# A change to a kernel

A Trainium2 kernel in Tile for eight cores. Each change is traced through the code before it is run; then its result is given, and at the end why.

## The inputs

From the reference program:

~~~python
kernel_name = 'mk_conv_seq_d1_conv_nchw128_a1e073'
_drawn_inputs = setup_float32
def setup_float32(seed: int = 0):
    np.random.seed(seed)
    _w = jnp.asarray
    def _rec_inputs():
        import jax
        import jax.numpy as jnp
        _gk = jax.random.key(0)
        x = -0.000125 + 0.9999 * jax.random.normal(jax.random.fold_in(_gk, 1), (4, 128, 128, 512), jnp.float32)
        return x
    x = _rec_inputs()
    def _L0_conv_setup():
        import jax, jax.numpy as jnp
        import numpy as np
        EPS = 1e-06
        KH, KW = (3, 3)
        def _rmsnorm2d(x, g):
            ms = jnp.mean(jnp.square(x), axis=1, keepdims=True)
            return x * jax.lax.rsqrt(ms + EPS) * g[None, :, None, None]
        key = jax.random.key(0)
        ks = jax.random.split(key, 5)
        B, C, F, T = (4, 128, 128, 512)
        H = 2 * C
        x = jax.random.normal(ks[0], (B, C, F, T), dtype=jnp.float32)
        g_norm = jnp.ones((C,), dtype=jnp.float32)
        w_in = jax.random.normal(ks[1], (2 * H, C), dtype=jnp.float32) * 0.05
        b_in = jnp.zeros((2 * H,), dtype=jnp.float32)
        w_dw = jax.random.normal(ks[2], (H, 1, KH, KW), dtype=jnp.float32) * 0.1
        b_dw = jnp.zeros((H,), dtype=jnp.float32)
        w_out = jax.random.normal(ks[3], (C, H), dtype=jnp.float32) * 0.05
        b_out = jnp.zeros((C,), dtype=jnp.float32)
        return {'x': x, 'g_norm': g_norm, 'w_in': w_in, 'b_in': b_in, 'w_dw': w_dw, 'b_dw': b_dw, 'w_out': w_out, 'b_out': b_out}
    _L0_conv_all = _L0_conv_setup()
    _L0_conv_in = {k: v for k, v in _L0_conv_all.items() if k in ('g_norm', 'w_in', 'b_in', 'w_dw', 'b_dw', 'w_out', 'b_out', )}
    del _L0_conv_all
    return {
        "x": x,
        "L0_conv_g_norm": _L0_conv_in["g_norm"],
        "L0_conv_w_in": _L0_conv_in["w_in"],
        "L0_conv_b_in": _L0_conv_in["b_in"],
        "L0_conv_w_dw": _L0_conv_in["w_dw"],
        "L0_conv_b_dw": _L0_conv_in["b_dw"],
        "L0_conv_w_out": _L0_conv_in["w_out"],
        "L0_conv_b_out": _L0_conv_in["b_out"],
    }
def setup_float32(seed=0):
    import zlib
    import numpy as np
    out = dict(_drawn_inputs(seed))
    spreads = {'L0_conv_g_norm': (1.0, 0.6),
     'L0_conv_b_in': (0.0, 0.8),
     'L0_conv_b_dw': (0.0, 0.1),
     'L0_conv_b_out': (0.0, 0.1)}
    factors = {}
    for name, (base, spread) in spreads.items():
        noise = np.random.default_rng([zlib.crc32(name.encode()), seed]).standard_normal(out[name].shape)
        drawn = base * np.exp(spread * noise) if base else spread * noise
        out[name] = jnp.asarray(drawn.astype(out[name].dtype))
    for name, factor in factors.items():
        out[name] = (out[name] * factor).astype(out[name].dtype)
    return out
def setup_inputs():
    return {k: jnp.asarray(v).astype(jnp.bfloat16) for k, v in setup_float32(0).items()}
~~~

## The kernel

This version passes the check below.

~~~python
import numpy as np
import concourse.bass as bass
from concourse import mybir
from concourse.libnrt import (
    PhysicalAddress,
    get_dma_mask_from_physical,
    logical_to_physical_core_id,
)
BF = mybir.dt.bfloat16
F32 = mybir.dt.float32
ACT = mybir.ActivationFunctionType
ALU = mybir.AluOpType
POOL = mybir.EngineType.Pool
C = 128
T = 512
TP = T + 2
ROWS = 64
G = 4
NCH = ROWS // G
EPS = 1e-6
GROUPS = [list(range(8))]
LAND = 6
ARMS = 512
SEQ = """
square:2 c2:-1 a0:0 b1:0 moments:2 flip:1
c3:-1 spread:1 a1:0 b2:0
c0:0 project:-1 a2:0 b3:0
c1:0 a3:0 b0:1
"""
def input_shard_spec():
    return {"x": (("core_a", "core_b"), None, None, None)}
def _masks_table():
    t = np.zeros((2, 128, 2), np.float32)
    par = (np.arange(128) // 32) % 2
    t[:] = 1.0
    t[0, par == 0, 0] = 0.0
    t[1, par == 1, 1] = 0.0
    return t
def _constant_loads(nc, const, work, ins):
    K, R = {}, {}
    def raw(name, shape, dtype=BF):
        R[name] = work.tile(shape, dtype, name=name)
        return R[name]
    sel = np.zeros((128, 32), np.float32)
    sel[np.arange(128), np.arange(128) % 32] = 1.0
    tables = np.concatenate([np.eye(128, dtype=np.float32), sel[:, 0:4], 0.5 * sel], axis=1)
    nc.scalar.dma_start(raw("tables", [128, 164], F32)[:], nc.inline_tensor(tables, name="tables_d")[:, :])
    nc.scalar.dma_start(
        raw("win_raw", [128, 4, 128])[:], ins["L0_conv_w_in"][:, :].rearrange("(k p) c -> p k c", p=128)
    )
    nc.scalar.dma_start(raw("g16", [128, 1])[:], ins["L0_conv_g_norm"][:].rearrange("(p o) -> p o", o=1))
    raw("bin16", [128, 2, 4])
    bin_v = ins["L0_conv_b_in"][:].rearrange("(s m i c) -> i c s m", s=2, m=4, i=2)
    raw("dw16", [128, 4, 9])
    dw_v = ins["L0_conv_w_dw"][:, :, :, :].rearrange("(m i c) o h w -> i c m (o h w)", m=4, i=2)
    for i in range(2):
        for par in range(2):
            p0 = 64 * i + 32 * par
            for half in range(2):
                nc.gpsimd.dma_start(R["bin16"][p0 : p0 + 32, half, :], bin_v[i, :, half, :])
    for i in range(2):
        for par in range(2):
            p0 = 64 * i + 32 * par
            nc.scalar.dma_start(R["dw16"][p0 : p0 + 32, :, :], dw_v[i])
    nc.scalar.dma_start(raw("wout_raw", [128, 256])[:], ins["L0_conv_w_out"][:, :])
    raw("bdw16", [128, 8])
    for q in range(4):
        nc.gpsimd.dma_start(R["bdw16"][32 * q : 32 * q + 32, :], ins["L0_conv_b_dw"][:].rearrange("(g p) -> p g", p=32))
    nc.gpsimd.dma_start(raw("bo16", [128, 1])[:], ins["L0_conv_b_out"][:].rearrange("(p o) -> p o", o=1))
    return K, R
def _norm_constants(nc, const, work, K):
    K["ones"] = const.tile([128, 1], BF, name="ones")
    nc.vector.memset(K["ones"][:], 1.0 / 128.0)
    K["mhalf"] = const.tile([128, 16], F32, name="mhalf")
    nc.vector.memset(K["mhalf"][:], -0.5)
    warm = work.tile([128, 1], F32, name="warm")
    nc.scalar.activation(warm[:], K["mhalf"][:, 0:1], ACT.Silu)
def _gate_constants(nc, const, work, psum, K, R):
    K["eye"] = const.tile([128, 128], BF, name="eye")
    nc.vector.tensor_copy(K["eye"][:], R["tables"][:, 0:128])
    K["pick"] = const.tile([128, 4, 128], BF, name="pick")
    nc.vector.tensor_copy(K["pick"][:], R["tables"][:, 128:132].unsqueeze(2).to_broadcast([128, 4, 128]))
    g = work.tile([128, 1], F32, name="g")
    nc.vector.tensor_copy(g[:], R["g16"][:])
    K["win"] = const.tile([128, 512], BF, name="win")
    for k in range(4):
        tp = psum.tile([128, 128], BF, name="tp", tag="b")
        nc.tensor.transpose(tp[:], R["win_raw"][:, k, :], K["eye"][:])
        nc.vector.tensor_scalar(K["win"][:, 128 * k : 128 * k + 128], tp[:], g[:, 0:1], None, ALU.mult)
    K["b_in"] = const.tile([128, 2, 4], F32, name="b_in")
    nc.vector.tensor_copy(K["b_in"][:, 0, :], R["bin16"][:, 0, :])
    nc.vector.tensor_scalar(K["b_in"][:, 1, :], R["bin16"][:, 1, :], 0.5, None, ALU.mult)
def _conv_constants(nc, const, work, K, R):
    wsel = work.tile([128, 4, 2, 3, 2], BF, name="wsel")
    nc.vector.memset(wsel[:], 0.0)
    for i in range(2):
        for par in range(2):
            p0 = 64 * i + 32 * par
            for ab in range(2):
                for q in range(2):
                    kf = 2 * ab + par - q
                    if 0 <= kf <= 2:
                        nc.vector.tensor_copy(
                            wsel[p0 : p0 + 32, :, ab, :, q], R["dw16"][p0 : p0 + 32, :, 3 * kf : 3 * kf + 3]
                        )
    K["taps"] = const.tile([128, 4, 2, 3, 64], BF, name="taps")
    nc.vector.tensor_tensor(
        K["taps"][:].rearrange("p m a t (q c) -> p (m a t q) c", q=2),
        R["tables"][:, 132:164].unsqueeze(1).to_broadcast([128, 48, 32]),
        wsel[:].rearrange("p m a t q -> p (m a t q)").unsqueeze(2).to_broadcast([128, 48, 32]),
        ALU.mult,
    )
    K["b_dw"] = const.tile([128, 8], F32, name="b_dw")
    nc.vector.tensor_copy(K["b_dw"][:], R["bdw16"][:])
def _project_constants(nc, const, work, psum, K, R):
    wrep = work.tile([128, 8, 4, 32], BF, name="wrep")
    for q in range(4):
        nc.vector.tensor_copy(wrep[:, :, q, :], R["wout_raw"][:].rearrange("p (g c) -> p g c", g=8))
    K["wout"] = const.tile([128, 8, 128], BF, name="wout")
    for k in range(8):
        tp = psum.tile([128, 128], BF, name="tp", tag="b")
        nc.tensor.transpose(tp[:], wrep[:, k, :, :].rearrange("p q c -> p (q c)"), K["eye"][:])
        nc.scalar.copy(K["wout"][:, k, :], tp[:])
    K["b_out"] = const.tile([128, 1], F32, name="b_out")
    nc.vector.tensor_copy(K["b_out"][:], R["bo16"][:])
def kernel(tc, ins, outs):
    nc = tc.nc
    x, out = ins["x"], outs[0]
    out_v = out[:, :, :, :].rearrange("b c (h f) t -> c b h (f t)", h=2)
    pid_sp = nc.sync.partition_id()
    half = nc.sync.snap(pid_sp % 2)
    masks_d = nc.inline_tensor(_masks_table(), name="mask_table")
    xv = x[:, :, :, :].rearrange("b c f t -> (b c) f t")
    with (
        tc.sbuf_pool(name="const", bufs=1) as const,
        tc.sbuf_pool(name="setup", bufs=1) as work,
        tc.sbuf_pool(name="land", bufs=1) as landp,
        tc.sbuf_pool(name="xin", bufs=6) as xin,
        tc.sbuf_pool(name="sqp", bufs=1) as sqp,
        tc.sbuf_pool(name="xnp", bufs=2) as xnp,
        tc.sbuf_pool(name="sig", bufs=2) as sig,
        tc.sbuf_pool(name="thp", bufs=3) as thp,
        tc.sbuf_pool(name="yp", bufs=3) as ypool,
        tc.sbuf_pool(name="zp", bufs=7) as zpool,
        tc.sbuf_pool(name="ob", bufs=4) as obp,
        tc.psum_pool(name="ps", bufs=4) as psum,
    ):
        duo = lambda name: psum.tile([128, 2, T], F32, name=name, tag="b")
        K, R = _constant_loads(nc, const, work, ins)
        masks = const.tile([128, 2], F32, name="masks")
        r4s = [const.tile([128, 4, 32], BF, name=f"r4_{s}") for s in range(2)]
        for t in r4s:
            nc.gpsimd.memset(t[:], 0.0)
        land = [landp.tile([128, 7, 2 * T], BF, name=f"land{s}") for s in range(LAND)]
        _norm_constants(nc, const, work, K)
        xs, sqs, ts, xns, ys, zs, ths = {}, {}, {}, {}, {}, {}, {}
        last = NCH - 1
        h0 = lambda k: 1 if k < 0 else 0
        def load(k):
            xg = xs[k] = xin.tile([128, G, T], BF, name="xg")
            if k < 0:
                nc.sync.dma_start(xg[:, 2:3, :], xv[:, bass.ds(half * 63, 1), :])
                nc.sync.dma_start(xg[:, 3:4, :], xv[:, bass.ds(half * 64, 1), :])
            elif k < NCH - 1:
                nc.sync.dma_start(xg[:], xv[:, bass.ds(half * 64 + 4 * k + 1, 4), :])
            else:
                nc.sync.dma_start(xg[:, 0:3, :], xv[:, bass.ds(half * 64 + 4 * k + 1, 3), :])
                nc.sync.dma_start(xg[:, 3:4, :], xv[:, bass.ds(half * 63 + 64, 1), :])
        def square(k):
            sq = sqs[k] = sqp.tile([128, G, T], BF, name="sq")
            r0 = 2 * h0(k)
            nc.vector.tensor_tensor(sq[:, r0:, :], xs[k][:, r0:, :], xs[k][:, r0:, :], ALU.mult)
        def flip(k):
            rt = duo("rt")[:, 0, 0:128]
            nc.tensor.matmul(rt, r4s[k % 2][:].rearrange("p r q -> p (r q)"), K["eye"][:], start=True, stop=True)
            t = ts[k] = sig.tile([128, 128], BF, name="rts")
            nc.scalar.copy(t[:], rt)
        def moments(k):
            ms = duo("ms")[:, 0, 0 : 4 * G]
            sq = sqs.pop(k)
            r0 = 2 * h0(k)
            for r in range(r0, 4):
                for q in range(4):
                    j = 4 * r + q
                    nc.tensor.matmul(ms[:, j : j + 1], sq[:, r, 128 * q : 128 * q + 128], K["ones"][:], start=True, stop=True)
            mse = sig.tile([128, 4 * G], F32, name="mse")
            nc.vector.tensor_scalar(mse[:, 4 * r0 :], ms[:, 4 * r0 :], EPS, None, ALU.add)
            nc.gpsimd.tensor_tensor(
                r4s[k % 2][:, r0:, 0:4], mse[:, 4 * r0 :].rearrange("p (r q) -> p r q", q=4),
                K["mhalf"][:, 4 * r0 :].rearrange("p (r q) -> p r q", q=4), ALU.pow,
            )
        def spread(k):
            t = ts.pop(k)
            hs = range(h0(k), 2)
            ps = {h: duo("ps") for h in hs}
            for q in range(4):
                for h in hs:
                    for j in range(2):
                        r = 2 * h + j
                        nc.tensor.matmul(
                            ps[h][:, j, 128 * q : 128 * q + 128], K["pick"][32 * r : 32 * r + 32, q, :],
                            t[32 * r : 32 * r + 32, :], start=True, stop=True, tile_position=(32 * r, 0),
                        )
            xn = xns[k] = xnp.tile([128, G, T], BF, name="xn")
            for h in hs:
                nc.vector.tensor_tensor(xn[:, 2 * h : 2 * h + 2, :], xs[k][:, 2 * h : 2 * h + 2, :], ps[h][:], ALU.mult)
        def gate_matmuls(p, k, m, s):
            xn = xns[k]
            for pair in range(h0(k), 2):
                for i in range(2):
                    for par in range(2):
                        o = 64 * i + 32 * par
                        c0 = 256 * s + 64 * m + 32 * i
                        nc.tensor.matmul(
                            p[o : o + 32, pair, :], K["win"][:, c0 : c0 + 32], xn[:, 2 * pair + par, :],
                            start=True, stop=True, tile_position=(0, o),
                        )
        def gate_b(k, m):
            if m == 0:
                ys[k] = ypool.tile([128, 4, 2, TP], BF, name="y")
                nc.gpsimd.memset(ys[k][:, :, :, 0:2], 0.0)
            p0 = h0(k)
            p = duo("pb")
            gate_matmuls(p, k, m, 1)
            th = ths[k, m] = thp.tile([128, 2, T], F32, name="th")
            nc.scalar.activation(th[:, p0:, :], p[:, p0:, :], ACT.Tanh, bias=K["b_in"][:, 1, m : m + 1], scale=0.5)
            nc.vector.tensor_scalar(th[:, p0:, :], th[:, p0:, :], 1.0, None, ALU.add)
        def gate_a(k, m):
            y, p0 = ys[k], h0(k)
            p = duo("pa")
            gate_matmuls(p, k, m, 0)
            th = ths.pop((k, m))
            nc.vector.scalar_tensor_tensor(
                y[:, m, p0:, 2:TP], p[:, p0:, :], K["b_in"][:, 0, m : m + 1], th[:, p0:, :], ALU.add, ALU.mult
            )
            edge = 0 if k < 0 else 1 if k == last else None
            if edge is not None:
                nc.vector.tensor_scalar(y[:, m, 1, 2:TP], y[:, m, 1, 2:TP], masks[:, edge : edge + 1], None, ALU.mult)
        def conv(k, m):
            yp, yc = ys[k - 1], ys[k]
            cs = duo("cs")
            for ab in range(2):
                for kt in range(3):
                    for j in range(2):
                        src = yp[:, m, 1] if j + ab == 0 else yc[:, m, j + ab - 1]
                        for i in range(2):
                            nc.tensor.matmul(
                                cs[64 * j : 64 * j + 64, i, :], K["taps"][64 * i : 64 * i + 64, m, ab, kt, :],
                                src[64 * i : 64 * i + 64, kt : kt + T],
                                start=(ab == 0 and kt == 0), stop=(ab == 1 and kt == 2), tile_position=(64 * i, 64 * j),
                            )
            z = zs[k, m] = zpool.tile([128, 2, T], BF, name="z")
            for i in range(2):
                g = 2 * m + i
                nc.scalar.activation(z[:, i, :], cs[:, i, :], ACT.Silu, bias=K["b_dw"][:, g : g + 1])
        def project(k):
            os_ = [duo(f"o{h}") for h in range(2)]
            for g in range(8):
                z = zs[k, g // 2]
                for r in range(4):
                    nc.tensor.matmul(
                        os_[r // 2][:, r % 2, :], K["wout"][32 * r : 32 * r + 32, g, :], z[32 * r : 32 * r + 32, g % 2, :],
                        start=(g == 0), stop=(g == 7), tile_position=(32 * r, 0),
                    )
            obs = [obp.tile([128, 2, T], BF, name="ob") for h in range(2)]
            shifted = lambda r: xs[k - 1][:, 3, :] if r == 0 else xs[k][:, r - 1, :]
            for h in range(2):
                ob = obs[h]
                if k >= last - 1:
                    for j in range(2):
                        nc.vector.scalar_tensor_tensor(
                            ob[:, j, :], os_[h][:, j, :], K["b_out"][:, 0:1], shifted(2 * h + j), ALU.add, ALU.add
                        )
                    continue
                nc.scalar.activation(ob[:], os_[h][:], ACT.Identity, bias=K["b_out"][:, 0:1])
                if h == 0:
                    for j in range(2):
                        nc.gpsimd.tensor_tensor(ob[:, j, :], ob[:, j, :], shifted(j), ALU.add)
                else:
                    nc.gpsimd.tensor_tensor(ob[:], ob[:], xs[k][:, 1:3, :], ALU.add)
            if k < last:
                return [(4 * k + 2 * h, obs[h][:]) for h in range(2)]
            return [(4 * k + r, obs[r // 2][:, r % 2 : r % 2 + 1, :]) for r in range(4)]
        pieces = [0]
        def exchange(k, parts):
            bufs = []
            for _, ob in parts:
                bufs.append(land[pieces[0] % LAND][:, :, 0 : ob.shape[1] * T])
                pieces[0] += 1
            with tc.collective(
                replica_groups=GROUPS, shared_outs=bufs, sems=len(parts), stream=("s", k % 2), alternate_barrier_sems=True
            ) as cc:
                for arm in tc.SwitchCoreId([POOL], n=ARMS):
                    rank = arm.logical % 8
                    base = arm.logical - rank
                    phys = [logical_to_physical_core_id(base + r, arm.node_id_4, trn_type="TRN2") for r in range(8)]
                    if rank:
                        dst = PhysicalAddress.from_phys(phys[0], node_id=arm.node_id_4)
                        for (_, ob), buf, sem in zip(parts, bufs, cc.sems):
                            cc.remote_dma(
                                buf[:, rank - 1, :], ob.rearrange("p r t -> p (r t)"),
                                remote_sem=sem, pid=dst.pnc, routing_id=dst.rid,
                                dma_engine_mask=get_dma_mask_from_physical(phys[rank], phys[0]),
                            )
                    else:
                        total = sum(bin(get_dma_mask_from_physical(phys[r], phys[0])).count("1") for r in range(1, 8))
                        cc.wait_entry_barrier(synchronizes=bufs)
                        for buf, sem in zip(bufs, cc.sems):
                            cc.wait_inc(sem, total, acquire=[buf])
            with tc.If(pid_sp == 0):
                for f, ob in parts:
                    nc.sync.dma_start(out_v[:, 0, 0, f * T : (f + ob.shape[1]) * T], ob.rearrange("p r t -> p (r t)"))
                for (f, ob), buf in zip(parts, bufs):
                    f0, f1 = f * T, (f + ob.shape[1]) * T
                    nc.sync.dma_start(out_v[:, 0, 1, f0:f1], buf[:, 0, :])
                    for b in range(1, 4):
                        nc.sync.dma_start(out_v[:, b, :, f0:f1], buf[:, 2 * b - 1 : 2 * b + 1, :])
        for k in range(-1, 1):
            load(k)
        nc.sync.dma_start(
            masks[:], masks_d[:, :, :].rearrange("h p m -> (h p) m")[bass.ds(half * 128, 128), :]
        )
        load(1)
        with tc.manual_schedule(engines={mybir.EngineType.PE, mybir.EngineType.Activation, mybir.EngineType.DVE}):
            for j in range(-3, NCH + 1):
                if 2 <= j + 3 <= last:
                    load(j + 3)
                for op in SEQ.split():
                    name, ch = op.split(":")
                    k = j + int(ch)
                    if not (0 if name[0] == "c" or name == "project" else -1) <= k <= last:
                        continue
                    if name == "square":
                        square(k)
                    elif name == "moments":
                        moments(k)
                        if k == -1:
                            _gate_constants(nc, const, work, psum, K, R)
                    elif name == "flip":
                        flip(k)
                    elif name == "spread":
                        spread(k)
                    elif name[0] == "b":
                        gate_b(k, int(name[1]))
                    elif name[0] == "a":
                        gate_a(k, int(name[1]))
                        if k == -1 and name == "a1":
                            _conv_constants(nc, const, work, K, R)
                        if k == 0 and name == "a1":
                            _project_constants(nc, const, work, psum, K, R)
                    elif name[0] == "c":
                        conv(k, int(name[1]))
                    elif name == "project":
                        exchange(k, project(k))
~~~

## The check

Each version is built for the chip and then run in the instruction-level simulator with its race detector on. The run must end, and the outputs must be finite and agree with the reference within bounds. A version can fail by a data race, a semaphore race, a deadlock, NaN or inf, wrong values, a read of memory that it has not written, or a refusal by the build. The simulator fills memory that was never written with NaN and refuses most reads of bytes that still belong to an earlier tile. Tile gives a tile its slot at its first write; tiles of one tag take their slots in the order in which the code first writes them, while other ready work may be reordered; a deadlock over slots is found when the kernel is built.

## Change 1, to the kernel above

~~~diff
--- before.py
+++ after.py
@@ -22,9 +22,9 @@
 LAND = 6
 ARMS = 512
 SEQ = """
-square:2 c2:-1 a0:0 b1:0 moments:2 flip:1
-c3:-1 spread:1 a1:0 b2:0
-c0:0 project:-1 a2:0 b3:0
+c2:-1 a0:0 b1:0 flip:1
+c3:-1 sp0:1 a1:0 b2:0 moments:2
+c0:0 sp1:1 project:-1 a2:0 b3:0 square:3
 c1:0 a3:0 b0:1
 """
 def input_shard_spec():
@@ -53,20 +53,20 @@
     bin_v = ins["L0_conv_b_in"][:].rearrange("(s m i c) -> i c s m", s=2, m=4, i=2)
     raw("dw16", [128, 4, 9])
     dw_v = ins["L0_conv_w_dw"][:, :, :, :].rearrange("(m i c) o h w -> i c m (o h w)", m=4, i=2)
-    for i in range(2):
-        for par in range(2):
-            p0 = 64 * i + 32 * par
-            for half in range(2):
-                nc.gpsimd.dma_start(R["bin16"][p0 : p0 + 32, half, :], bin_v[i, :, half, :])
-    for i in range(2):
-        for par in range(2):
-            p0 = 64 * i + 32 * par
-            nc.scalar.dma_start(R["dw16"][p0 : p0 + 32, :, :], dw_v[i])
-    nc.scalar.dma_start(raw("wout_raw", [128, 256])[:], ins["L0_conv_w_out"][:, :])
+    blocks = [(i, 64 * i + 32 * par) for i in range(2) for par in range(2)]
+    for i, p0 in blocks:
+        nc.scalar.dma_start(R["bin16"][p0 : p0 + 32, :, :].rearrange("p s m -> p (s m)"), bin_v[i])
+    raw("wout_raw", [128, 256])
     raw("bdw16", [128, 8])
-    for q in range(4):
-        nc.gpsimd.dma_start(R["bdw16"][32 * q : 32 * q + 32, :], ins["L0_conv_b_dw"][:].rearrange("(g p) -> p g", p=32))
-    nc.gpsimd.dma_start(raw("bo16", [128, 1])[:], ins["L0_conv_b_out"][:].rearrange("(p o) -> p o", o=1))
+    raw("bo16", [128, 1])
+    def late():
+        for i, p0 in blocks:
+            nc.sync.dma_start(R["dw16"][p0 : p0 + 32, :, :], dw_v[i])
+        for q in range(4):
+            nc.sync.dma_start(R["bdw16"][32 * q : 32 * q + 32, :], ins["L0_conv_b_dw"][:].rearrange("(g p) -> p g", p=32))
+        nc.sync.dma_start(R["wout_raw"][:], ins["L0_conv_w_out"][:, :])
+        nc.sync.dma_start(R["bo16"][:], ins["L0_conv_b_out"][:].rearrange("(p o) -> p o", o=1))
+    R["late"] = late
     return K, R
 def _norm_constants(nc, const, work, K):
     K["ones"] = const.tile([128, 1], BF, name="ones")
@@ -189,21 +189,21 @@
                 r4s[k % 2][:, r0:, 0:4], mse[:, 4 * r0 :].rearrange("p (r q) -> p r q", q=4),
                 K["mhalf"][:, 4 * r0 :].rearrange("p (r q) -> p r q", q=4), ALU.pow,
             )
-        def spread(k):
-            t = ts.pop(k)
-            hs = range(h0(k), 2)
-            ps = {h: duo("ps") for h in hs}
+        def spread(k, h):
+            if h < h0(k):
+                return
+            t = ts[k]
+            ps = duo("ps")
             for q in range(4):
-                for h in hs:
-                    for j in range(2):
-                        r = 2 * h + j
-                        nc.tensor.matmul(
-                            ps[h][:, j, 128 * q : 128 * q + 128], K["pick"][32 * r : 32 * r + 32, q, :],
-                            t[32 * r : 32 * r + 32, :], start=True, stop=True, tile_position=(32 * r, 0),
-                        )
-            xn = xns[k] = xnp.tile([128, G, T], BF, name="xn")
-            for h in hs:
-                nc.vector.tensor_tensor(xn[:, 2 * h : 2 * h + 2, :], xs[k][:, 2 * h : 2 * h + 2, :], ps[h][:], ALU.mult)
+                for j in range(2):
+                    r = 2 * h + j
+                    nc.tensor.matmul(
+                        ps[:, j, 128 * q : 128 * q + 128], K["pick"][32 * r : 32 * r + 32, q, :],
+                        t[32 * r : 32 * r + 32, :], start=True, stop=True, tile_position=(32 * r, 0),
+                    )
+            if k not in xns:
+                xns[k] = xnp.tile([128, G, T], BF, name="xn")
+            nc.vector.tensor_tensor(xns[k][:, 2 * h : 2 * h + 2, :], xs[k][:, 2 * h : 2 * h + 2, :], ps[:], ALU.mult)
         def gate_matmuls(p, k, m, s):
             xn = xns[k]
             for pair in range(h0(k), 2):
@@ -313,42 +313,52 @@
                 for (f, ob), buf in zip(parts, bufs):
                     f0, f1 = f * T, (f + ob.shape[1]) * T
                     nc.sync.dma_start(out_v[:, 0, 1, f0:f1], buf[:, 0, :])
-                    for b in range(1, 4):
-                        nc.sync.dma_start(out_v[:, b, :, f0:f1], buf[:, 2 * b - 1 : 2 * b + 1, :])
+                    nc.sync.dma_start(out_v[:, 1:4, :, f0:f1], buf[:, 1:7, :].rearrange("p (b h) n -> p b h n", h=2))
         for k in range(-1, 1):
             load(k)
         nc.sync.dma_start(
             masks[:], masks_d[:, :, :].rearrange("h p m -> (h p) m")[bass.ds(half * 128, 128), :]
         )
+        R["late"]()
         load(1)
+        load(2)
+        def run(name, k):
+            if not (0 if name[0] == "c" or name == "project" else -1) <= k <= last:
+                return
+            if name == "square":
+                square(k)
+            elif name == "moments":
+                moments(k)
+            elif name == "flip":
+                flip(k)
+            elif name[0:2] == "sp":
+                spread(k, int(name[2]))
+            elif name[0] == "b":
+                gate_b(k, int(name[1]))
+            elif name[0] == "a":
+                gate_a(k, int(name[1]))
+            elif name[0] == "c":
+                conv(k, int(name[1]))
+            elif name == "project":
+                exchange(k, project(k))
+        def run_all(ops, j):
+            for op in ops.split():
+                name, ch = op.split(":")
+                k = j + int(ch)
+                if j == 0 and name in ("b1", "b2", "b3"):
+                    m = name[1]
+                    run("b" + m, -1)
+                    run("a" + m, -1)
+                run(name, k)
         with tc.manual_schedule(engines={mybir.EngineType.PE, mybir.EngineType.Activation, mybir.EngineType.DVE}):
-            for j in range(-3, NCH + 1):
-                if 2 <= j + 3 <= last:
+            run_all("square:-1 moments:-1 square:0 moments:0", 0)
+            _gate_constants(nc, const, work, psum, K, R)
+            run_all("square:1 flip:-1 sp1:-1 b0:-1 a0:-1 flip:0 sp0:0 sp1:0 moments:1 b0:0", 0)
+            _conv_constants(nc, const, work, K, R)
+            run_all("square:2", 0)
+            for j in range(NCH + 1):
+                if 3 <= j + 3 <= last:
                     load(j + 3)
-                for op in SEQ.split():
-                    name, ch = op.split(":")
-                    k = j + int(ch)
-                    if not (0 if name[0] == "c" or name == "project" else -1) <= k <= last:
-                        continue
-                    if name == "square":
-                        square(k)
-                    elif name == "moments":
-                        moments(k)
-                        if k == -1:
-                            _gate_constants(nc, const, work, psum, K, R)
-                    elif name == "flip":
-                        flip(k)
-                    elif name == "spread":
-                        spread(k)
-                    elif name[0] == "b":
-                        gate_b(k, int(name[1]))
-                    elif name[0] == "a":
-                        gate_a(k, int(name[1]))
-                        if k == -1 and name == "a1":
-                            _conv_constants(nc, const, work, K, R)
-                        if k == 0 and name == "a1":
-                            _project_constants(nc, const, work, psum, K, R)
-                    elif name[0] == "c":
-                        conv(k, int(name[1]))
-                    elif name == "project":
-                        exchange(k, project(k))
+                run_all(SEQ, j)
+                if j == 0:
+                    _project_constants(nc, const, work, psum, K, R)
~~~

### Trace

**Step 1. The hunks in order.**
- `SEQ`: `spread` is split into `sp0` and `sp1`. `moments:2` moves to the second row, and `square:2` becomes `square:3` in the third.
- `_constant_loads`: the `bin16` loads become four, on the ACT queue, each with a flattened destination. `dw16`, `bdw16`, `wout_raw` and `bo16` move into `late()` on the SP queue.
- `spread(k, h)`: one PSUM tile per call. `xns[k]` (tag `xn`, two slots) is made by the first half that runs, and `ts[k]` is no longer popped.
- `exchange`: three output DMAs merge into one with a four-dimensional view.
- Driver: `late()` and `load(2)` are issued early, a prologue is written out, and `run_all` inserts gates of chunk -1 before `b1`, `b2`, `b3` when `j == 0`. `_project_constants` follows trip 0, and the loop starts at 0.

**Step 2. Does the `bin16` load pair equal shapes?** The destination `R["bin16"][p0 : p0 + 32, :, :].rearrange("p s m -> p (s m)")` is [32, 8]. The source `bin_v[i]`, from `"(s m i c) -> i c s m"`, is [32, 2, 4]. Both have 256 elements in the order (c, s, m). The source steps are 256 for s and 64 for m, so s and m merge into 8 steps of 64, and the values would land correctly. Whether `dma_start` accepts unequal ranks is decided by unseen builder code, and the Trainium skill does not say. This stays a possible refusal, not a certain one.

**Step 3. Are the moved constants written before they are read?** `R["late"]()` is called before the scheduled block and writes `dw16` in four blocks (partitions 0, 32, 64, 96), `bdw16` in four, and all of `wout_raw` and `bo16`. `_conv_constants` and `_project_constants` are traced after it. Tile orders each read behind its DMA. Closed.

**Step 4. Does the merged output map the same rows?** `buf[:, 1:7, :]` viewed as (b h) with h=2 gives rows 1+2b'+h. For output batch b = b'+1 that is 2b-1+h, as in the removed loop. For the last chunk a piece has one row, n=512, and the slice of `buf` keeps that width. The mapping agrees.

**Step 5. Do `sq` (one slot) and `r4s` survive the new order?** The prologue gives square -1, moments -1, square 0, moments 0, square 1, moments 1, square 2. Trip 0 gives moments 2, square 3, and trip 1 gives moments 3, square 4. Each square follows the previous chunk's moments. For `r4s`, flip(-1) precedes moments(1) on index 1, and flip(0) precedes moments(2) on index 0. In trip 0 `flip:1` precedes `moments:2`, and in trip 1 flip(2) precedes moments(3). No slot is wanted early.

**Step 6. Does `xin` with six slots suffice?** Chunks -1 to 2 are loaded first, then 3 in trip 0, 4 in trip 1 and 5 in trip 2. Chunk 5 takes the slot of chunk -1, whose last reader is project(0) (`shifted(0)`) in trip 1. In general load(j+3) wants the slot of chunk j-3, last read by project(j-2) in trip j-1. The count is exact and works.

**Step 7. Are conv's `y` inputs ready?** conv(0, m) reads `ys[-1][:, m, 1]` and `ys[0]`. a0:-1 runs in the prologue, a1:-1 before b1:0, a2:-1 before b2:0, and a3:-1 before b3:0. c0:0 and c1:0 come in trip 0, c2:0 and c3:0 in trip 1. The three `y` slots hold -1, 0 and 1, and chunk 2 arrives at the end of trip 1 after conv(0, 3).

**Step 8. Does `xn` with two slots survive trip 0?** Its first writes in order are:
- `sp1:-1` makes xn[-1], slot 0 (`sp0:-1` would return by `h < h0(k)`).
- `sp0:0` makes xn[0], slot 1.
- `sp0:1`, in the second row of `SEQ` at j=0, makes xn[1], which needs slot 0.

The readers of xn[-1] are `gate_matmuls` for chunk -1, through `xn = xns[k]`. The expanded order of trip 0 is: a0:0, b1:-1, a1:-1, b1:0, flip 1, **sp0:1**, a1:0, **b2:-1, a2:-1**, b2:0, moments 2, c0:0, sp1:1, a2:0, **b3:-1, a3:-1**, b3:0. Four groups of xn[-1] readers stand after the write that wants its slot.

**Step 9. Can the machine get past that point?** The multiply `nc.vector.tensor_tensor(xns[k][:, 2 * h : 2 * h + 2, :], ...)` for k=1, h=0 waits for xn[-1] to be released, so for the PE work of a3:-1. The block is under `tc.manual_schedule(engines={PE, Activation, DVE})`, which by its name keeps these engines in written order; its body is not shown. DVE then stops at that multiply.

PE may run ahead, but the PSUM tag `b` has four slots of two banks:
- `ps` of sp0:1 is held until the stopped multiply reads it.
- `pa` of a1:0 is held, because its reader is a later DVE instruction.
- `pb` of b2:-1 is freed by Tanh on ACT.
- `pa` of a2:-1 is held by DVE.
- `pb` of b2:0 is freed by ACT if a `th` slot is available.
- `ms` of moments(2) needs square 2, which DVE finished in the prologue, and it is held until DVE's `mse`.

Four slots are now held by DVE readers, and c0:0 cannot get `cs`. PE never reaches b3:-1 or a3:-1. The three `th` slots would also fill, since a1:0 and a2:-1 do not finish on DVE. The cycle is closed: DVE waits for PE's a3:-1, and PE waits for DVE's releases.

**Step 10. Does a steady trip have the same fault?** At j=1, `sp0:1` writes xn[2] in the slot of xn[0], last read by a3:0 in trip 0. Later trips are sound, so only the inserted chunk -1 gates break the count. In the removed code all gates of chunk -1 ran in trips -2 and -1, and spread(1) came in trip 0 after a3:-1.

**Step 11. Remaining places.** `ts` comes from `sig` with two slots. flip(1) takes the slot of `rts` -1, whose reader sp1:-1 is past. `h0(k)` still guards chunk -1, so only PSUM halves that were written are read.

**Step 12. Weighing.** The `xn` cycle follows on every schedule that keeps DVE in written order. The unequal ranks in step 2 rest on an unseen check. If the scheduler could delay the multiply of sp0:1, the version might go through, but the manual block speaks against that. The forecast is a deadlock over the slots of `xn`, found at the build.

Verdict before the run: it deadlocks (chance of passing: 7 in 100).

### Result

The version deadlocked.

~~~text
concourse.bass_interp.DeadlockException: Deadlock detected!
Tile y_2007 (needed by I-2008, InstMemset from kernel.py::221) is waiting for a slot of tag 'y' (without tag= or offset=, a tile's tag is its name) of pool 'yp' (bufs=3); all of that tag's slots are held by y_261, y_323, y_583.
Tile xg_2021 (needed by I-2022, InstDMACopy from kernel.py::165) is waiting for a slot of tag 'xg' (without tag= or offset=, a tile's tag is its name) of pool 'xin' (bufs=6); all of that tag's slots are held by xg_164, xg_167, xg_180, xg_182, xg_357, xg_629.
Tile xn_409 (needed by I-410, InstTensorTensor from kernel.py::206) is waiting for a slot of tag 'xn' (without tag= or offset=, a tile's tag is its name) of pool 'xnp' (bufs=2); all of that tag's slots are held by xn_259, xn_291.
Tile cs_468 (needed by I-469, InstMatmult from kernel.py::247) is waiting for a slot of tag 'b' of pool 'ps' (bufs=4); all of that tag's slots are held by ms_448, pa_411, pa_429, ps_400.
If the tiles on a line above must be live at the same time, raise bufs= for their tag or give some of them another tag.
Core 0, ins I-420, InstTensorScalarPtr from kernel.py::233 deadlocked waiting for instruction I-410, InstTensorTensor from kernel.py::206 to start in instruction I-420
Core 0, ins I-428, InstTensorScalarPtr from kernel.py::227 deadlocked waiting for instruction I-420, InstTensorScalarPtr from kernel.py::233 to start in instruction I-428
Core 0, ins I-434, InstTensorScalarPtr from kernel.py::233 deadlocked waiting for instruction I-428, InstTensorScalarPtr from kernel.py::227 to complete in instruction I-434
Core 0, ins I-435, InstTensorScalarPtr from kernel.py::238 deadlocked waiting for instruction I-434, InstTensorScalarPtr from kernel.py::233 to complete in instruction I-435
Core 0, ins I-447, InstTensorScalarPtr from kernel.py::227 deadlocked waiting for instruction I-435, InstTensorScalarPtr from kernel.py::238 to start in instruction I-447
[cut]
~~~

## Trying a fix

Steps 8 and 9 found it. xn_409, wanted by I-410, is chunk 1's tile. Its two slots hold xn_259 and xn_291, chunks -1 and 0. cs_468 is c0:0, stopped by ps_400, pa_411, pa_429 and ms_448. Trip 0 needs three live xn tiles, so a third slot keeps the new order.

~~~diff
--- before.py
+++ after.py
@@ -138,5 +138,5 @@
         tc.sbuf_pool(name="xin", bufs=6) as xin,
         tc.sbuf_pool(name="sqp", bufs=1) as sqp,
-        tc.sbuf_pool(name="xnp", bufs=2) as xnp,
+        tc.sbuf_pool(name="xnp", bufs=3) as xnp,
         tc.sbuf_pool(name="sig", bufs=2) as sig,
         tc.sbuf_pool(name="thp", bufs=3) as thp,
~~~

Chunk 1 gets its own slot, and chunk 2 takes chunk -1's in trip 1, after a3:-1. PE, Activation and DVE then wait only on earlier written work; PSUM, th, y and z counts hold. The slot adds 4096 bytes per partition to roughly 196000, below about 208 KiB. The remaining risk is a fault hidden behind the deadlock, such as the merged output DMA or the flattened bin16 load, but both map correctly and were traced past. Chance of passing: 88 in 100.

The patched version was refused by the build.

~~~text
ValueError: Unable to balance aps with more than 3 dims for APs out and land0_152 with shapes [128, 3, 2, 1024] and [128, 6, 1, 1024]; aps [[65536, 128], [8388608, 3], [32768, 2], [1, 1024]] and [[7168, 128], [1024, 6], [1, 1], [1, 1024]]
Generated at kernel.py:316
ant_traceback:   File "test.py", line 546, in test_kernel
_ret = kernel(tc, ins, outs)
File "kernel.py", line 362, in kernel
run_all(SEQ, j)
File "kernel.py", line 352, in run_all
run(name, k)
File "kernel.py", line 343, in run
exchange(k, project(k))
File "kernel.py", line 316, in exchange
nc.sync.dma_start(out_v[:, 1:4, :, f0:f1], buf[:, 1:7, :].rearrange("p (b h) n -> p b h n", h=2))
[cut]
~~~

### A second try, on top of the first

The deadlock message is gone, and a refusal that it likely hid now shows. Line 316 is the merged output DMA, which step 4 checked for values only. With n=1024, out needs partition, batch, h and n: steps 65536, 8388608, 32768 and 1, counts 128, 3, 2 and 1024. The batch step is not 2 times 32768, so they cannot merge, while land0_152 folds its (b h) rows into six of step 1024. The balance allows three dims and out has four. The traceback is cut after line 316. A repair must leave at most three dims on each side. One DMA per h moves three batches: out is [128, 3, n], and the buffer rows are 1+h, 3+h and 5+h. That keeps two DMAs where the old loop had three, and it covers the one-row pieces too.

~~~diff
--- before.py
+++ after.py
@@ -314,5 +314,7 @@
                     f0, f1 = f * T, (f + ob.shape[1]) * T
                     nc.sync.dma_start(out_v[:, 0, 1, f0:f1], buf[:, 0, :])
-                    nc.sync.dma_start(out_v[:, 1:4, :, f0:f1], buf[:, 1:7, :].rearrange("p (b h) n -> p b h n", h=2))
+                    rest = buf[:, 1:7, :].rearrange("p (b h) n -> p b h n", h=2)
+                    for h in range(2):
+                        nc.sync.dma_start(out_v[:, 1:4, h, f0:f1], rest[:, :, h, :])
         for k in range(-1, 1):
             load(k)
~~~

Each DMA now has three dims on both sides: out steps 65536, 8388608 and 1, buffer steps 7168, 2048 and 1. The two cover all six rows, so the values stay as in step 4. Indexing h inside a four-dimensional view follows the printed bin_v pattern. The bin16 load merges to eight steps of 64 and is issued earlier, so it likely passed the same balance. What remains is a race or a wrong value that only the simulated run can show. Chance of passing: 88 in 100.

The patched version passed the check.

The pass confirms the two patches together; the third `xn` slot was not passed alone, and the version was not run on a chip. The patch cures both faults and leaves the new order intact. It gives up 4096 bytes per partition and the single merged output DMA. Two DMAs stand where the change had one, so the merge is partly undone. "Traced past" was no proof: that DMA was refused next.

## Why change 1 failed

Two rules decide the case. By the text of the check, a tile gets its slot at its first write, so it waits while every slot of its tag is held. The names in the message show that this wait closed a cycle between DVE and PE. In the passing kernel `spread:1` for chunk 1 came in trip 0, after every gate of chunk -1 in trips -2 and -1, so two `xn` slots were enough.

The second rule is from the refusal of the first try: the two sides of one DMA must balance within three dims, however exactly their rows agree. The removed loop over `b` fixed the batch in each DMA, which kept `out` at partition, h and n. Step 4 compared rows and widths, and that does not show whether the pattern fits.

On a chip. The build stops while the instructions are being ordered, so no program exists and nothing reaches a chip.

The trace in hindsight. The forecast was right about the deadlock. Step 8 decided it by expanding trip 0 and finding `sp0:1` ahead of the last readers of xn[-1]. Step 9 named the PSUM holders that the message lists: `ps`, two `pa` and `ms`.

Step 9 rested on the unseen body of `manual_schedule`; the stalled chain of DVE instructions supports its reading. Step 2's doubt about unequal ranks is settled for this check: the patched version keeps those `bin16` lines and passes. Step 4's row mapping holds, since the patched version moves the same rows from the same view, but the trace never counted the dims of the merged DMA. The waiting lines for `y` and `xg` are likely later tiles stuck behind the same cycle and do not contradict steps 6 and 7.

To carry over. When a prologue is rewritten so that one chunk's consumers are interleaved into a later trip, list the tag's first writes against the last readers of the tile whose slot each takes, and check that no in-order engine must write before those readers can run. When DMAs are merged, count the dims that remain on each side after folding, as well as matching the rows.
